# A change to a kernel

A Trainium2 kernel in Tile. Each change is traced through the code before it is run; then its result is given, and at the end why.

## The inputs

The reference program's inputs, by name, type and shape:

~~~text
x: float32 [2, 96, 128, 128]
L0_conv_in_w: float32 [4, 384, 96]
L0_conv_conv_w: float32 [4, 192, 4]
L0_conv_conv_b: float32 [4, 192]
L0_conv_xproj_w: float32 [4, 38, 192]
L0_conv_dt_w: float32 [4, 192, 6]
L0_conv_dt_b: float32 [4, 192]
L0_conv_A_log: float32 [4, 192, 16]
L0_conv_Dp: float32 [4, 192]
L0_conv_outp_w: float32 [4, 96, 192]
L0_conv_fuse_w: float32 [96, 384]
L0_conv_fuse_b: float32 [96]
L0_ffn_W1: float32 [384, 96]
L0_ffn_b1: float32 [384]
L0_ffn_W2: float32 [96, 384]
L0_ffn_b2: float32 [96]
L1_conv_kernel: float32 [96, 96, 3, 3]
L1_ffn_W1: float32 [384, 96]
L1_ffn_b1: float32 [384]
L1_ffn_W2: float32 [96, 384]
L1_ffn_b2: float32 [96]
~~~

## The kernel

This version passes the check below.

~~~python
from contextlib import ExitStack
from functools import partial
import numpy as np
import concourse.bass as bass
import concourse.tile as tile
from concourse import mybir
from concourse._compat import with_exitstack
F32 = mybir.dt.float32
F16 = mybir.dt.float16
BF16 = mybir.dt.bfloat16
F8 = mybir.dt.float8e5
AF = mybir.ActivationFunctionType
ALU = mybir.AluOpType
PSUM = bass.MemoryType.PSUM
DRAM = bass.MemoryType.DRAM
NB = 2
C = 96
W = 128
L = W * W
T = 512
NT = L // T
R = T // W
S = 16
RK = 6
DI = 192
HID = 384
PAIRS = ((0, 2), (1, 3))
NG = 3
COPIES = 16
B_AHEAD = 3
C_AHEAD = 2
AHEAD = 2
BY_POOL = ()
BCO = 32
NBC = 4 * S
@with_exitstack
def tile_metaformer(ctx: ExitStack, tc: tile.TileContext, a: dict, out: bass.AP):
    nc = tc.nc
    cpool = ctx.enter_context(tc.tile_pool(name="const", bufs=1))
    accp = ctx.enter_context(tc.tile_pool(name="accp", bufs=1))
    dpool = ctx.enter_context(tc.tile_pool(name="dram", bufs=2, space=DRAM))
    def const(name, shape):
        t = cpool.tile(list(shape), F32, name=name)
        nc.sync.dma_start(t, a[name])
        return t
    mean_w = cpool.tile([C, C], F32, name="mean_w")
    nc.vector.memset(mean_w, 1.0 / C)
    eps_c = cpool.tile([128, 1], F32, name="eps_c")
    nc.vector.memset(eps_c, 1e-6)
    eps_t = cpool.tile([128, 1], F32, name="eps_t")
    nc.vector.memset(eps_t, 1e-5)
    minus_one = cpool.tile([128, 1], F32, name="minus_one")
    nc.vector.memset(minus_one, -1.0)
    ident = const("ident", (128, 128))
    center = cpool.tile([C, C], F32, name="center")
    nc.vector.tensor_scalar_add(center, ident[0:C, 0:C], -1.0 / C)
    inz = const("inz", (C, 4, DI))
    convb = const("convb", (128, 2, NG))
    bcw = const("bcw", (128, 2, NG, BCO + NBC))
    dtw = const("dtw", (2 * RK, 2, NG * 128))
    dtb = const("dtb", (128, 2, NG))
    fuseb = const("fuseb", (C, 1))
    amat = cpool.tile([128, 2, NG, S], F32, name="amat")
    dmat = cpool.tile([128, 2, NG, 128], F32, name="dmat")
    gmat = cpool.tile([128, 2, NG + 1, C], F32, name="gmat")
    inx = cpool.tile([C, 4, 4, DI], F32, name="inx")
    nc.vector.memset(gmat, 0.0)
    with tc.tile_pool(name="prep", bufs=1) as pp, tc.tile_pool(name="prep_ps", bufs=2, space=PSUM) as pps:
        alog = pp.tile([128, 2, NG, S], F32, name="alog")
        nc.sync.dma_start(alog, a["alog"])
        nc.scalar.activation(alog, alog, AF.Exp)
        nc.vector.tensor_scalar_mul(amat, alog, -1.0)
        dskip = pp.tile([128, 2, NG], F32, name="dskip")
        nc.sync.dma_start(dskip, a["dskip"])
        for pi in range(2):
            for g in range(NG):
                nc.vector.tensor_scalar_mul(dmat[:, pi, g, :], ident, dskip[:, pi, g : g + 1])
        inxw = pp.tile([C, 4, DI], F32, name="inxw")
        nc.sync.dma_start(inxw, a["inx"])
        taps = pp.tile([C, 4, 4, DI], F32, name="taps")
        nc.sync.dma_start(taps, a["taps"].broadcast_to((C, 4, 4, DI)))
        for d in range(4):
            nc.vector.tensor_tensor(inx[:, d], taps[:, d], inxw[:, d, None, :].broadcast_to((C, 4, DI)), ALU.mult)
        outw = pp.tile([C, 4, DI], F32, name="outw")
        nc.sync.dma_start(outw, a["outw"])
        fusew = pp.tile([C, 4, C], F32, name="fusew")
        nc.sync.dma_start(fusew, a["fusew"])
        for pi, (da, db) in enumerate(PAIRS):
            pieces = [
                (slice(0, 128), da, 0, 128),
                (slice(0, 64), da, 128, 192),
                (slice(64, 128), db, 0, 64),
                (slice(0, 128), db, 64, 192),
            ]
            for g, (rows, d, lo, hi) in enumerate(pieces):
                ps = pps.tile([128, C], F32, name="ps")
                nc.tensor.matmul(ps[rows, :], outw[:, d, lo:hi], fusew[:, d, :], start=True, stop=True)
                nc.vector.tensor_copy(gmat[rows, pi, g, :], ps[rows, :])
    def layernorm(x, eps, dst, wp, psp, bufs=2, **cast):
        xm = psp.tile([C, T], F32, name="xm", bufs=bufs)
        nc.tensor.matmul(xm, center, x, start=True, stop=True)
        yield
        sq = wp.tile([C, T], F32, name="sq")
        nc.scalar.activation(sq, xm, AF.Square)
        yield
        v = psp.tile([C, T], F32, name="v")
        nc.tensor.matmul(v, mean_w, sq, start=True, stop=True)
        yield
        rs = wp.tile([C, T], F32, name="rs")
        nc.scalar.activation(rs, v, AF.Ln, bias=eps)
        nc.scalar.activation(rs, rs, AF.Exp, scale=-0.5)
        yield
        if len(dst.shape) == 3:
            xm, rs = (t.rearrange("c (h w) -> c h w", w=W) for t in (xm, rs))
        nc.vector.tensor_tensor(dst, xm, rs, ALU.mult, **cast)
    def together(*streams):
        turn = 0
        streams, done = list(streams), object()
        while streams:
            left = []
            for at, g in streams:
                if turn < at or next(g, done) is not done:
                    left.append((at, g))
            streams = left
            turn += 1
    def in_order(st):
        et = mybir.EngineType
        st.enter_context(tc.manual_schedule(engines={et.Activation, et.DVE, et.Pool, et.PE, et.SP}))
    def normalize(b, acc, xnr, xnc):
        blk = 4 * T
        with ExitStack() as st:
            pool = lambda n, bufs, **kw: st.enter_context(tc.tile_pool(name=n, bufs=bufs, **kw))
            full, wp, psp = pool("n1", 1), pool("n2", 3), pool("n_ps", 3, space=PSUM)
            in_order(st)
            nc.scalar.preload_act_table_set("natural_log_exp_and_others")
            xn = full.tile([C, L], F32, name="xn")
            for j in range(L // blk):
                sl = bass.ts(j, blk)
                nc.sync.dma_start(acc[:, sl], a["x"][b, :, sl])
            def one(r):
                sl = bass.ts(r, T)
                yield from layernorm(acc[:, sl], eps_c[0:C, 0:1], xn[:, sl], wp, psp, 5)
                if (r + 1) % 4 == 0:
                    sl = bass.ts(r // 4, blk)
                    nc.sync.dma_start(xnr[:, sl], xn[:, sl])
            together(*((r, one(r)) for r in range(NT)))
            cols = xn.rearrange("c (h w) -> c w h", w=W)
            for j in range(L // blk):
                stg = wp.tile([C, blk], F32, name="stg")
                half = blk // W // 2
                for i, eng in enumerate((nc.gpsimd.tensor_copy, nc.scalar.copy)):
                    eng(
                        stg[:, i * half * W : (i + 1) * half * W].rearrange("c (w h) -> c w h", h=W),
                        cols[:, j * 2 * half + i * half : j * 2 * half + (i + 1) * half, :],
                    )
                nc.sync.dma_start(xnc[:, bass.ts(j, blk)], stg)
    def mamba(acc, xnr, xnc):
        with ExitStack() as st:
            pool = lambda n, bufs, **kw: st.enter_context(tc.tile_pool(name=n, bufs=bufs, **kw))
            io, one, two, gen = pool("io", 1), pool("one", 1), pool("two", 2), pool("gen", 4)
            ps_w, ps_y, ps_m = (pool(n, k, space=PSUM) for n, k in (("ps_w", 3), ("ps_y", 1), ("ps_m", 1)))
            rows_d = pool("rows_d", 3, space=DRAM)
            hst = one.tile([128, NG, S], F32, name="hst")
            enter = one.tile([128, NG, S], F32, name="enter")
            acc_w = acc.rearrange("c (h w) -> c w h", w=W)
            def misc():
                return ps_m.tile([128, T], F32, name="misc")
            def inproj(pi, g, w, src, taps):
                ps = misc()
                for k in taps:
                    se = {"start": k == taps[0], "stop": k == taps[-1]}
                    for d, rows, lo, hi in (
                        ((0, slice(0, 128), 0, 128),),
                        ((0, slice(0, 64), 128, 192), (1, slice(64, 128), 0, 64)),
                        ((1, slice(0, 128), 64, 192),),
                    )[g]:
                        nc.tensor.matmul(ps[rows, :], w(PAIRS[pi][d], k, lo, hi), src[d][:, k : k + T], **se)
                return ps
            def prologue(pi, i, d):
                rev = pi == 1
                lo = L - (i + 1) * T if rev else i * T
                src = []
                def load():
                    for n, dram in (("xa", xnr), ("xb", xnc)):
                        t = io.tile([C, T + 3], F32, name=n)
                        if i == 0:
                            nc.gpsimd.memset(t[:, T : T + 3] if rev else t[:, 0:3], 0.0)
                            nc.sync.dma_start(t[:, 0:T] if rev else t[:, 3 : T + 3], dram[:, lo : lo + T])
                        else:
                            nc.sync.dma_start(t, dram[:, lo : lo + T + 3] if rev else dram[:, lo - 3 : lo + T])
                        src.append(t[:, ::-1] if rev else t)
                    d["dt"], d["dtu"], d["yg"] = [], [], []
                def conv(g):
                    d["ps"] = inproj(pi, g, lambda dd, k, lo, hi: inx[:, dd, k, lo:hi], src, (0, 1, 2, 3))
                def conv_out(g):
                    if g == 0:
                        d["xc"] = two.tile([128, NG, T], F32, name="xc")
                    nc.scalar.activation(d["xc"][:, g, :], d["ps"], AF.Identity, bias=convb[:, pi, g : g + 1])
                def gate(g):
                    d["ps"] = inproj(pi, g, lambda dd, k, lo, hi: inz[:, dd, lo:hi], src, (3,))
                def gate_out(g):
                    if g == 0:
                        d["sz"] = two.tile([128, NG, T], F32, name="sz")
                    nc.scalar.copy(d["sz"][:, g, :], d["ps"])
                def silu(name):
                    nc.scalar.activation(d[name], d[name], AF.Silu)
                    nc.scalar.preload_act_table_set("natural_log_exp_and_others")
                def rows():
                    d["ps"] = misc()
                    for g in range(NG):
                        nc.tensor.matmul(
                            d["ps"][0 : BCO + NBC, :], bcw[:, pi, g, :], d["xc"][:, g, :], start=g == 0, stop=g == NG - 1
                        )
                def rows_out():
                    d["rows"] = one.tile([BCO + NBC, T], F32, name="rows")
                    nc.scalar.copy(d["rows"], d["ps"][0 : BCO + NBC, :])
                    d["bcd"] = rows_d.tile([2, 2 * COPIES, S + 1, T], F32, name="bcd")
                    for n in range(4):
                        to = d["bcd"][n // 2, n % 2 * COPIES : (n % 2 + 1) * COPIES, 0:S, :]
                        r = d["rows"][BCO + n * S : BCO + (n + 1) * S, None, :].broadcast_to((S, COPIES, T))
                        nc.sync.dma_start(to.rearrange("n s t -> s n t"), r)
                def dt_in(g):
                    d["ps"] = misc()
                    w = dtw[:, pi, g * 128 : (g + 1) * 128]
                    nc.tensor.matmul(d["ps"], w, d["rows"][0 : 2 * RK, :], start=True, stop=True)
                def dt_exp(g):
                    bias = dtb[:, pi, g : g + 1]
                    d["e"] = one.tile([128, T], F32, name="e")
                    nc.scalar.activation(d["e"], d["ps"], AF.Abs, bias=bias)
                    dt = gen.tile([128, T], F32, name="dt")
                    nc.scalar.activation(dt, d["ps"], AF.Relu, bias=bias)
                    nc.scalar.activation(d["e"], d["e"], AF.Exp, scale=-1.0)
                    d["dt"].append(dt)
                def dt_ln(g):
                    d["q"] = one.tile([128, T], F32, name="q")
                    nc.scalar.activation(d["q"], d["e"], AF.Identity, bias=1.0)
                    d["ln"] = one.tile([128, T], F32, name="ln")
                    nc.scalar.activation(d["ln"], d["q"], AF.Ln)
                    nc.scalar.activation(d["q"], d["q"], AF.Identity, bias=minus_one[:, 0:1])
                def dt_q(g):
                    nc.gpsimd.tensor_tensor(d["q"], d["e"], d["q"], ALU.subtract)
                def dt_log(g):
                    nc.gpsimd.tensor_tensor(d["ln"], d["ln"], d["q"], ALU.add)
                def dt_sum(g):
                    nc.gpsimd.tensor_tensor(d["dt"][g], d["dt"][g], d["ln"], ALU.add)
                def dt_u(g):
                    dtu = gen.tile([128, T], F32, name="dtu")
                    nc.gpsimd.tensor_tensor(dtu, d["dt"][g], d["xc"][:, g, :], ALU.mult)
                    d["dtu"].append(dtu)
                at = [(0, 0, load), (8, 1, partial(silu, "xc")), (14, 1, partial(silu, "sz"))]
                at += [(12, 0, rows), (12, 1, rows_out)]
                for g, k in enumerate((4, 5, 6)):
                    at += [(k, 0, partial(conv, g)), (k, 1, partial(conv_out, g))]
                for g, k in enumerate((7, 10, 11)):
                    at += [(k, 0, partial(gate, g)), (k, 1, partial(gate_out, g))]
                for g, k in enumerate((13, 18, 21)):
                    pieces = (0, 0, dt_in), (0, 1, dt_exp), (1, 1, dt_ln), (2, 0, dt_q), (3, 0, dt_log), (3, 0, dt_sum), (4, 0, dt_u)
                    at += [(k + m, where, partial(f, g)) for m, where, f in pieces]
                return sorted(at, key=lambda p: p[:2])
            def row_tile(d, g, s, k, ahead):
                t = gen.tile([128, 4, T], F32, name=f"row{k}", bufs=ahead + 1)
                src = d["bcd"][k, COPIES // 2 * g : COPIES // 2 * g + COPIES, None, s : s + 4, :]
                nc.sync.dma_start(t, src.broadcast_to((COPIES, 128 // COPIES, 4, T)))
                return t
            def entering(pi, d, g):
                nc.scalar.activation(enter[:, g, :], amat[:, pi, g, :], AF.Exp, scale=d["dt"][g][:, 0:1])
                nc.gpsimd.tensor_tensor(enter[:, g, :], enter[:, g, :], hst[:, g, :], ALU.mult)
            def b_part(i, d, g, s, b):
                nc.gpsimd.tensor_tensor(b, d["dtu"][g][:, None, :].broadcast_to((128, 2, T)), b, ALU.mult)
                if i > 0:
                    nc.gpsimd.tensor_tensor(b[:, :, 0], b[:, :, 0], enter[:, g, s : s + 2], ALU.add)
            def decay(pi, d, g, s):
                da = ps_w.tile([128, 2, T], F32, name="da")
                for j in range(2):
                    nc.scalar.activation(da[:, j, :], d["dt"][g], AF.Exp, scale=amat[:, pi, g, s + j : s + j + 1])
                return da
            def scan(j, da, b, h):
                nc.vector.tensor_tensor_scan(h[:, j, :], da[:, j, :], b[:, j, :], 0.0, ALU.mult, ALU.add)
            def sums(s, y, c):
                for j in range(2):
                    nc.tensor.matmul(y, ident, c[:, j, :], start=False, stop=s + j == S - 1)
            def by_pool(s, y, h, c):
                nc.gpsimd.tensor_tensor(c, h, c, ALU.mult)
                sums(s, y, c)
            def gated(pi, d, g, y):
                t = d["sz"][:, g, :]
                nc.vector.tensor_tensor(t, y, t, ALU.mult)
                d["yg"].append(t[:, ::-1] if pi == 1 else t)
            def project(pi, i, d, g):
                lo = L - (i + 1) * T if pi == 1 else i * T
                d["acc"] = acc[:, lo : lo + T] if g == 1 else acc_w[:, lo // W : lo // W + R, :]
                d["po"] = misc()[0:C, :]
                nc.tensor.matmul(d["po"], ident[0:C, 0:C], d["acc"], start=True, stop=False)
                for k in range(2):
                    nc.tensor.matmul(d["po"], gmat[:, pi, 2 * g - 2 + k, :], d["yg"][g - 1 + k], start=False, stop=k == 1)
            def collect(pi, d, g):
                if g == 1 and pi == 0:
                    nc.scalar.activation(d["acc"], d["po"], AF.Identity, bias=fuseb[:, 0:1])
                else:
                    nc.scalar.copy(d["acc"], d["po"] if g == 1 else d["po"].rearrange("c (w h) -> c w h", h=W))
            in_order(st)
            steps = [(pi, i) for pi in range(2) for i in range(NT)]
            units = [(g, s) for g in range(NG) for s in range(0, S, 2)]
            nu = len(units)
            total = nu * len(steps)
            state = [{} for _ in steps]
            todo = {}
            def later(k, where, f, *args):
                todo.setdefault((k, where), []).append(partial(f, *args))
            def issue(k, where):
                for f in todo.pop((k, where), ()):
                    f()
            for _, _, f in prologue(*steps[0], state[0]):
                f()
            bs, cs, das, hs = {}, {}, {}, {}
            def fetch(k, n, ahead, m):
                if k < total:
                    t = row_tile(state[k // nu], *units[k % nu], n, ahead)
                    m[k], m[k + 1] = t[:, 0:2, :], t[:, 2:4, :]
            def feed(k):
                if k < total:
                    n = k // nu
                    b_part(steps[n][1], state[n], *units[k % nu], bs[k])
            def feed_decay(k):
                if k < total:
                    n = k // nu
                    das[k] = decay(steps[n][0], state[n], *units[k % nu])
            ys = {}
            def behind(k):
                n, u = divmod(k, nu)
                (pi, i), d, (g, s) = steps[n], state[n], units[u]
                h, c = hs.pop(k), cs.pop(k)
                if (g, s) not in BY_POOL:
                    nc.vector.tensor_tensor(c, h, c, ALU.mult)
                nc.scalar.copy(hst[:, g, s : s + 2], h[:, :, T - 1])
                if s == 0:
                    if k > 0:
                        pn, pu = divmod(k - 1, nu)
                        gated(steps[pn][0], state[pn], units[pu][0], ys.pop(k - 1))
                    y = ps_y.tile([128, T], F32, name="y")
                    nc.tensor.matmul(y, dmat[:, pi, g, :], d["xc"][:, g, :], start=True, stop=False)
                else:
                    y = ys.pop(k - 1)
                ys[k] = y
                if (g, s) in BY_POOL:
                    later(k + 1, 1, by_pool, s, y, h, c)
                else:
                    sums(s, y, c)
                if k == total - 1:
                    gated(pi, d, g, y)
                if s == S - 2 and g > 0:
                    later(k + 4, 0, project, pi, i, d, g)
                    later(k + 4, 1, collect, pi, d, g)
            for m, (n, ahead) in ((bs, (0, B_AHEAD)), (cs, (1, C_AHEAD))):
                for k in range(ahead):
                    fetch(2 * k, n, ahead, m)
            for k in range(AHEAD):
                feed(k)
                feed_decay(k)
            for k in range(total + 6):
                n, u = divmod(k, nu)
                if u == 0 and n + 1 < len(steps):
                    for m, where, f in prologue(*steps[n + 1], state[n + 1]):
                        later(k + m, where, f)
                    if steps[n + 1][1] > 0:
                        for g in range(NG):
                            later(k + nu - 4 + nu // NG * g, 1, entering, steps[n + 1][0], state[n + 1], g)
                if k % 2 == 0:
                    fetch(k + 2 * B_AHEAD, 0, B_AHEAD, bs)
                feed(k + AHEAD)
                issue(k, 0)
                if k < total:
                    (g, s) = units[u]
                    da, b = das.pop(k), bs.pop(k)
                    hs[k] = b if (g, s) in BY_POOL else da
                    scan(0, da, b, hs[k])
                if 0 < k <= total:
                    behind(k - 1)
                if k < total:
                    scan(1, da, b, hs[k])
                if k % 2 == 0:
                    fetch(k + 2 * C_AHEAD, 1, C_AHEAD, cs)
                feed_decay(k + AHEAD)
                issue(k, 1)
    def ffn_and_conv(b, acc):
        with ExitStack() as st:
            pool = lambda n, bufs, **kw: st.enter_context(tc.tile_pool(name=n, bufs=bufs, **kw))
            one, wp = pool("f1", 1), pool("f2", 3)
            psp = pool("f_ps", 2, space=PSUM)
            in_order(st)
            kw = one.tile([C, 9, C], F32, name="kw")
            nc.sync.dma_start(kw, a["kw"])
            layers = []
            for n in range(2):
                w1f = one.tile([C, HID], F32, name=f"w1f{n}")
                nc.sync.dma_start(w1f, a[f"w1_{n}"])
                w1 = one.tile([C, HID], F8, name=f"w1{n}")
                nc.vector.tensor_copy(w1, w1f, saturate=False)
                w2f = one.tile([128, 3, C], F32, name=f"w2f{n}")
                nc.sync.dma_start(w2f, a[f"w2_{n}"])
                w2 = one.tile([128, 3, C], F8, name=f"w2{n}")
                nc.vector.tensor_copy(w2, w2f, saturate=False)
                bs = []
                for name, rows, cols in ((f"b1_{n}", 128, 3), (f"b2_{n}", C, 1)):
                    bf = one.tile([rows, cols], F32, name=f"f{name}")
                    nc.sync.dma_start(bf, a[name])
                    b8 = one.tile([rows, cols], F8, name=f"q{name}")
                    nc.vector.tensor_copy(b8, bf, saturate=False)
                    bq = one.tile([rows, cols], F32, name=name)
                    nc.vector.tensor_copy(bq, b8)
                    bs.append(bq)
                layers.append((w1, w2, *bs))
            pad = one.tile([C, W + 2, W + 2], F32, name="pad")
            for edge in (pad[:, 0, :], pad[:, W + 1, :], pad[:, :, 0], pad[:, :, W + 1]):
                nc.gpsimd.memset(edge, 0.0)
            def ffn(n, r):
                w1, w2, b1, b2 = layers[n]
                x = acc[:, r * T : (r + 1) * T]
                xq = wp.tile([C, T], F8, name="xq")
                yield from layernorm(x, eps_t[0:C, 0:1], xq, wp, psp, saturate=False)
                yield
                ph, h16 = [None] * 3, [None] * 3
                hq = wp.tile([128, 3, T], F8, name="hq")
                def up(m):
                    ph[m] = psp.tile([128, T], F32, name="ph", bufs=3)
                    nc.tensor.matmul(ph[m], w1[:, m * 128 : (m + 1) * 128], xq, start=True, stop=True)
                def half(m):
                    h16[m] = wp.tile([128, T], F16, name="h16", bufs=6)
                    nc.scalar.copy(h16[m], ph[m])
                def relu(m):
                    nc.vector.tensor_scalar(h16[m], h16[m], b1[:, m : m + 1], 0.0, ALU.add, ALU.max)
                    nc.vector.tensor_copy(hq[:, m, :], h16[m], saturate=False)
                up(0), up(1)
                yield
                half(0), half(1), up(2)
                yield
                relu(0), relu(1), half(2)
                yield
                relu(2)
                po = psp.tile([C, T], F32, name="po", tag="v")
                for m in range(3):
                    nc.tensor.matmul(po, w2[:, m, :], hq[:, m, :], start=m == 0, stop=m == 2)
                yield
                y16 = wp.tile([C, T], F16, name="y16")
                nc.scalar.copy(y16, po)
                yield
                nc.vector.tensor_scalar(y16, y16, b2[:, 0:1], None, ALU.add)
                nc.gpsimd.tensor_tensor(x, x, y16, ALU.add)
                if n == 1:
                    nc.sync.dma_start(out[b, :, r * T : (r + 1) * T], x)
            def conv(r):
                pc = psp.tile([C, T], F32, name="pc", bufs=1)
                for t in range(9):
                    ky, kx = t // 3, t % 3
                    rows = pad[:, r * R + ky : (r + 1) * R + ky, kx : kx + W]
                    nc.tensor.matmul(pc, kw[:, t, :], rows, start=t == 0, stop=t == 8)
                    yield
                sl = slice(r * T, (r + 1) * T)
                nc.vector.tensor_tensor(acc[:, sl], acc[:, sl], pc, ALU.add)
            def to_pad(r):
                return layernorm(
                    acc[:, r * T : (r + 1) * T], eps_c[0:C, 0:1],
                    pad[:, 1 + r * R : 1 + (r + 1) * R, 1 : 1 + W], wp, psp,
                )
            stages = ((0, 0, partial(ffn, 0)), (3, 0, conv), (4, 1, partial(ffn, 1)), (1, 5, to_pad))
            for r in range(NT + 4):
                together(*((at, f(r - lag)) for lag, at, f in stages if 0 <= r - lag < NT))
    for b in range(NB):
        acc = accp.tile([C, L], F32, name="acc")
        xnr = dpool.tile([C, L], F32, name="xnr")
        xnc = dpool.tile([C, L], F32, name="xnc")
        normalize(b, acc, xnr, xnc)
        mamba(acc, xnr, xnc)
        ffn_and_conv(b, acc)
def _layout(v):
    f = np.float32
    order = [d for pair in PAIRS for d in pair]
    rows = lambda w: w[order].reshape(2, NG, 128, -1).transpose(2, 0, 1, 3)
    xw = v["L0_conv_xproj_w"]
    bcw = np.zeros((2, 2 * DI, BCO + NBC), f)
    dtw = np.zeros((2 * RK, 2, 2 * DI), f)
    for pi, pair in enumerate(PAIRS):
        for k, d in enumerate(pair):
            at = slice(k * DI, (k + 1) * DI)
            for j in range(2):
                to = slice(BCO + (2 * j + k) * S, BCO + (2 * j + k + 1) * S)
                bcw[pi, at, to] = xw[d, RK + j * S : RK + (j + 1) * S].T
            bcw[pi, at, k * RK : (k + 1) * RK] = xw[d, :RK].T
            dtw[k * RK : (k + 1) * RK, pi, at] = v["L0_conv_dt_w"][d].T
    grouped = lambda w: w.reshape(2, NG, 128, -1).transpose(2, 0, 1, 3)
    out = {
        "x": v["x"].reshape(NB, C, L),
        "ident": np.eye(128, dtype=f),
        "inx": v["L0_conv_in_w"][:, :DI].transpose(2, 0, 1),
        "inz": v["L0_conv_in_w"][:, DI:].transpose(2, 0, 1),
        "taps": v["L0_conv_conv_w"].transpose(0, 2, 1)[None],
        "convb": rows(v["L0_conv_conv_b"])[..., 0],
        "bcw": grouped(bcw),
        "dtw": dtw,
        "dtb": rows(v["L0_conv_dt_b"])[..., 0],
        "alog": rows(v["L0_conv_A_log"]),
        "dskip": rows(v["L0_conv_Dp"])[..., 0],
        "outw": v["L0_conv_outp_w"].transpose(1, 0, 2),
        "fusew": v["L0_conv_fuse_w"].reshape(C, 4, C).transpose(2, 1, 0),
        "fuseb": v["L0_conv_fuse_b"].reshape(C, 1),
        "kw": v["L1_conv_kernel"].transpose(1, 2, 3, 0).reshape(C, 9, C),
    }
    for n in range(2):
        p = f"L{n}_ffn_"
        out[f"w1_{n}"] = v[p + "W1"].T
        out[f"b1_{n}"] = v[p + "b1"].reshape(3, 128).T
        out[f"w2_{n}"] = v[p + "W2"].T.reshape(3, 128, C).transpose(1, 0, 2)
        out[f"b2_{n}"] = v[p + "b2"].reshape(C, 1)
    return {k: np.ascontiguousarray(w) for k, w in out.items()}
def kernel(**inputs):
    import concourse.bacc as bacc
    from concourse.bass_utils import run_bass_kernel_spmd as run
    nc = bacc.Bacc("TRN2", target_bir_lowering=False, num_devices=1)
    arrays, args = {}, {}
    for name, w in _layout({k: np.asarray(w) for k, w in inputs.items()}).items():
        arrays[f"in_{name}_dram"] = w
        args[name] = nc.dram_tensor(f"in_{name}_dram", w.shape, mybir.dt.from_np(w.dtype), kind="ExternalInput").ap()
    out = nc.dram_tensor("out_0_dram", (NB, C, L), F32, kind="ExternalOutput").ap()
    with tile.TileContext(nc) as tc:
        tile_metaformer(tc, args, out)
    r = run(nc, [arrays], core_ids=[0])
    return r.results[0]["out_0_dram"].reshape(NB, C, W, W)
~~~

## The check

Each version is built for the chip and then run in the instruction-level simulator with its race detector on. The run must end, and the outputs must be finite and agree with the reference within bounds. A version can fail by a data race, a semaphore race, a deadlock, NaN or inf, wrong values, a read of memory that it has not written, or a refusal by the build. The simulator fills memory that was never written with NaN and refuses most reads of bytes that still belong to an earlier tile. Tile gives a tile its slot at its first write; tiles of one tag take their slots in the order in which the code first writes them, while other ready work may be reordered; a deadlock over slots is found when the kernel is built.

## Change 1, to the kernel above

~~~diff
--- before.py
+++ after.py
@@ -214,6 +214,7 @@
                 def rows_out():
                     d["rows"] = one.tile([BCO + NBC, T], F32, name="rows")
                     nc.scalar.copy(d["rows"], d["ps"][0 : BCO + NBC, :])
+                def rows_to_dram():
                     d["bcd"] = rows_d.tile([2, 2 * COPIES, S + 1, T], F32, name="bcd")
                     for n in range(4):
                         to = d["bcd"][n // 2, n % 2 * COPIES : (n % 2 + 1) * COPIES, 0:S, :]
@@ -247,14 +248,14 @@
                     dtu = gen.tile([128, T], F32, name="dtu")
                     nc.gpsimd.tensor_tensor(dtu, d["dt"][g], d["xc"][:, g, :], ALU.mult)
                     d["dtu"].append(dtu)
-                at = [(0, 0, load), (8, 1, partial(silu, "xc")), (14, 1, partial(silu, "sz"))]
-                at += [(12, 0, rows), (12, 1, rows_out)]
-                for g, k in enumerate((4, 5, 6)):
-                    at += [(k, 0, partial(conv, g)), (k, 1, partial(conv_out, g))]
-                for g, k in enumerate((7, 10, 11)):
-                    at += [(k, 0, partial(gate, g)), (k, 1, partial(gate_out, g))]
-                for g, k in enumerate((13, 18, 21)):
-                    pieces = (0, 0, dt_in), (0, 1, dt_exp), (1, 1, dt_ln), (2, 0, dt_q), (3, 0, dt_log), (3, 0, dt_sum), (4, 0, dt_u)
+                at = [(0, 0, load), (8, 1, partial(silu, "xc")), (12, 1, partial(silu, "sz"))]
+                at += [(12, 1, rows), (13, 0, rows_out), (13, 1, rows_to_dram)]
+                for g, (k, where) in enumerate(((3, 1), (5, 0), (6, 1))):
+                    at += [(k, where, partial(conv, g)), (k + 1, where, partial(conv_out, g))]
+                for g, k in enumerate((9, 10, 11)):
+                    at += [(k, 1, partial(gate, g)), (k + 1, 0, partial(gate_out, g))]
+                for g, k in enumerate((14, 17, 20)):
+                    pieces = (0, 1, dt_in), (1, 0, dt_exp), (1, 1, dt_ln), (3, 0, dt_q), (4, 0, dt_log), (4, 0, dt_sum), (5, 0, dt_u)
                     at += [(k + m, where, partial(f, g)) for m, where, f in pieces]
                 return sorted(at, key=lambda p: p[:2])
             def row_tile(d, g, s, k, ahead):
~~~

### Trace

1. Hunks in order.
- `rows_out` is split. The copy into `rows` stays, and a new `rows_to_dram` holds the `bcd` allocation and its four DMAs.
- `silu("sz")` moves from (14,1) to (12,1). `rows` moves to (12,1), `rows_out` to (13,0), and the DMAs to (13,1).
- `conv` moves to (3,1), (5,0), (6,1), with `conv_out` one k later in the same half.
- `gate` moves to (9,1), (10,1), (11,1), with `gate_out` at (10,0), (11,0), (12,0).
- The dt chains start at 14, 17, 20: `dt_in` (k,1), exp (k+1,0), ln (k+1,1), q (k+3,0), log and sum (k+4,0), u (k+5,0).
- Touched: the one-slot PSUM tag `misc`, the key `d["ps"]`, tags `rows`, `e`, `q`, `ln`, `xc`, `sz`, `dt`, `dtu`, `xa`/`xb`, and DRAM `bcd`. No shape changes.

2. `rows_to_dram`. Does it use a name before it exists? It reads `d["rows"]`, set at (13,0), and runs at (13,1). The first reader of `bcd` for the next step is `fetch(k + 2 * B_AHEAD, 0, ...)`. `nu` is 3*8 = 24, so the unit 24 fetch comes at k = 18. The C fetch `k + 2 * C_AHEAD` comes at k = 20. Both follow 13, so the key exists and the tile dependency orders the DMAs. `rows` has one slot: its last reader is `dt_in(2)` at (20,1), and the next write is at 24+13 = 37. Closed.

3. `d["ps"]` is one key per step. Writer/reader pairs: conv (3,1)-(4,1), (5,0)-(6,0), (6,1)-(7,1); gate (9,1)-(10,0), (10,1)-(11,0), (11,1)-(12,0); rows (12,1)-(13,0); dt (14,1)-(15,0), (17,1)-(18,0), (20,1)-(21,0). No pair overlaps the next, so no reader picks up another writer's tile. The first prologue runs the same sorted list straight through and keeps this order.

4. Silu order. `silu("xc")` at (8,1) follows `conv_out(2)` at (7,1). `silu("sz")` at (12,1) follows `gate_out(2)` at (12,0). At (12,1) the stable sort puts silu first and then `rows`, which reads `xc`, already finished at 8. Each silu still ends with `preload_act_table_set("natural_log_exp_and_others")`, ahead of the later Exp and Ln on the in-order ScalarE stream.

5. One-slot `e`, `q`, `ln`. Group 0: e at (15,0), q and ln at (15,1), `dt_q` at (17,0), log and sum at (18,0). Group 1 writes a new `e` at (18,0), after `dt_q(0)`. It writes new `q` and `ln` at (18,1), after log and sum at (18,0). The keys still name the group 0 tiles when `dt_log(0)` runs, because `dt_exp(1)` replaces only `e`. Group 2 repeats this: e at (21,0) after (20,0), q at (21,1) after (21,0). Its q, log and u fall at 23, 24, 25, and the following step's first `e` comes at 24+15 = 39. Closed.

6. Unit 24 is fed at k = 22 and needs `dtu[0]` (19) and `dt[0]` (18). `entering` for g=0 at (20,1) needs `dt[0]`. Group 1 units begin at 32, are fed at 30, and need 22; `entering` at 28 needs sum(1) at 21. Group 2 begins at 40, is fed at 38, and needs 25. All are in order, the last step included, since its prologue ends one unit into that step.

7. Rotation of `gen`, four slots. `dt0` of n+1 takes the slot of `dt2` of n-1, last decayed in the previous step. `dt1` at 18 takes that of `dt0` of n, whose last decay (unit 7) is issued at k = 5. `dt2` at 21 takes that of `dt1` of n, last used at 13. `dtu` follows the same pattern at 19, 22, 25. `xc` and `sz` have two slots: `xc` at (4,1) replaces the n-1 tile, whose last use was in that step's loop; `sz` at (10,0) replaces a tile whose last `project` reader is at offset 3. `xa`/`xb` are last read at (10,1) and (11,1) and reloaded at 24.

8. `misc` also serves `project`/`collect`. `later(k + 4, ...)` for units 15 and 23 gives offset 19 and 27, the latter being offset 3 of the next step. At 19 no new `misc` opens: the neighbours are (18,0) and (20,1). At offset 3, `project` is at (3,0) and `collect` at (3,1), and the new `conv(0)` is also at (3,1). Which comes first? At loop k = 24 the prologue entries are appended at the top, and `behind(23)` appends `collect` afterwards. So the list at (27,1) is `[conv(0), collect]`, and conv's first matmul is written before the reader of `po` in the only slot.

9. Does that close a cycle? The TensorE order is project's three matmuls, then conv(0), which waits for the old `misc` to be released. The release needs `collect` on ScalarE. ScalarE holds, before `collect`, `decay` for unit 29 and the `hst` copy. That decay needs a `da` slot, with three slots and units 27 and 28 live; unit 26's readers (the product, the `hst` copy) are issued earlier in k = 27 and do not need conv(0). `collect` needs only project's matmuls, which precede conv(0) on TensorE. project's `yg` inputs come from `gated`, the last one issued in `behind(24)` at k = 25. `conv_out(0)` is at (28,1), behind `collect`. The wait edges therefore run TensorE to ScalarE to earlier TensorE work, with no return.

10. Could conv overwrite `po` before it is read? The release depends on every accessor, `collect` among them, so conv's matmul waits for it. `po` is kept in the older step's `d["po"]`, apart from the new `d["ps"]`. The Trainium skill says concurrent access by two engines to one PSUM bank and quadrant raises a collision; that same wait keeps ScalarE's read and conv's write apart. The accumulation starts with `start` at `taps[0]`. In group 1 the two halves write different quadrants (rows 0:64 and 64:128), so their flags stay independent, as the skill's PSUM page states.

11. Weighing. Renaming, values, rotation and table order all close. The riskiest new access is conv(0) taking the single `misc` slot ahead of `collect` in program order. It closes because `collect` sits on another engine and depends only on TensorE work already issued before conv(0). The remaining doubt is whether the builder's slot assignment accepts that order under the manual schedule; by per-engine ordering it should. The forecast is a pass, with a deadlock over `misc` as the alternative.

Verdict before the run: it passes the check (chance of passing: 72 in 100).

### Result

The version passed the check. It also gave the right result on a Trainium2 chip.

## Why change 1 passed

A near version deadlocked:

~~~text
DeadlockException: Deadlock detected!
Tile acc_31938 (needed by I-31954, InstDMACopy from kernel.py::139) is waiting for a slot of tag 'acc' (without tag= or offset=, a tile's tag is its name) of pool 'accp' (bufs=1); all of that tag's slots are held by acc_148.
Tile misc_1147 (needed by I-1148, InstMatmult from kernel.py::294) is waiting for a slot of tag 'misc' (without tag= or offset=, a tile's tag is its name) of pool 'ps_m' (bufs=1); all of that tag's slots are held by misc_1142.
[cut]
~~~

From that version to this one:

~~~diff
--- before.py
+++ after.py
@@ -249,7 +249,7 @@
                     nc.gpsimd.tensor_tensor(dtu, d["dt"][g], d["xc"][:, g, :], ALU.mult)
                     d["dtu"].append(dtu)
-                at = [(0, 0, load), (7, 1, partial(silu, "xc")), (12, 1, partial(silu, "sz"))]
+                at = [(0, 0, load), (8, 1, partial(silu, "xc")), (12, 1, partial(silu, "sz"))]
                 at += [(12, 1, rows), (13, 0, rows_out), (13, 1, rows_to_dram)]
-                for g, (k, where) in enumerate(((3, 0), (4, 1), (6, 0))):
+                for g, (k, where) in enumerate(((3, 1), (5, 0), (6, 1))):
                     at += [(k, where, partial(conv, g)), (k + 1, where, partial(conv_out, g))]
                 for g, k in enumerate((9, 10, 11)):
~~~

It could most easily have broken at the one-slot tag `misc` (`ps_m`, bufs=1), where the first `conv` in the prologue of one step meets the last `project` and `collect` of the step two before it (the prologue of step n+1 runs during step n, and that `project` belongs to step n-1). `later(k + 4, 0, project, ...)` for unit 23 lands at offset 27, which is offset 3 of the next step. The prologue entries are appended earlier, at the top of `u == 0`, so in one half `conv(0)` comes first.

The passing line puts `conv(0)` at `(3, 1)`. `project` has issued at (27,0), and the list at (27,1) is `conv(0)`, `collect`. The conv matmul waits for `collect`, which is on another engine and needs only the earlier project matmuls.

In the near version `conv(0)` is at `(3, 0)`, ahead of `project`. `project` then waits for `conv_out(0)` at (28,0), which ScalarE holds behind `collect` at (27,1), which waits for `project`. The message agrees: misc_1142 plus the four taps of group 0 reaches misc_1147, and I-1148 is the matmul at line 294, which counts out to the first one in `project`. The `acc` entry is likely only downstream.

The rule comes from the code and the stated slot order: the first writes to one tag follow code order, and each engine keeps its order.

The trace in hindsight. The forecast was right. Steps 8 and 9 decided it: they found that `project` issues at (27,0), before `conv(0)` at (27,1), and that `collect` waits only on earlier TensorE work. The near version's message names exactly this pair of tiles in `misc`. The result settles step 11's doubt about whether "the builder's slot assignment accepts that order": it did. That doubt was a guess about the builder; no step rested on left-out lines. The chip run also gave the right result.

To carry over. When a change moves work that opens a one-slot tile into a schedule shared with other users of that tag, list each slot of the schedule in append order and check that the tile's release does not sit, in one engine's order or through what it depends on, behind an instruction that waits for the next tile of the tag.
